# A change to a kernel

A Trainium2 kernel in raw Bass. Each change is traced through the code before it is run; then its result is given, and at the end why.

## The inputs

The reference program's inputs, by name, type and shape:

~~~text
L0_attn_x: float32 [8, 512, 256]
L0_attn_norm_w: float32 [256]
L0_attn_norm_b: float32 [256]
L0_attn_in_w: float32 [256, 1024]
L0_attn_in_b: float32 [1024]
L0_attn_conv_w: float32 [512, 4]
L0_attn_conv_b: float32 [512]
L0_attn_bc_w: float32 [512, 32]
L0_attn_bc_b: float32 [32]
L0_attn_dtr_w: float32 [512, 16]
L0_attn_dtr_b: float32 [16]
L0_attn_dt_w: float32 [16, 512]
L0_attn_dt_b: float32 [512]
L0_attn_out_w: float32 [512, 256]
L0_attn_out_b: float32 [256]
L0_ffn_wqkv: float32 [2, 256, 1536]
L0_ffn_q_scale: float32 [2, 64]
L0_ffn_k_scale: float32 [2, 64]
L0_ffn_wo: float32 [2, 512, 256]
L0_ffn_ln_g: float32 [2, 256]
L0_ffn_ln_b: float32 [2, 256]
L0_ffn_w1: float32 [2, 256, 1364]
L0_ffn_b1: float32 [2, 1364]
L0_ffn_w2: float32 [2, 682, 256]
L0_ffn_b2: float32 [2, 256]
L1_attn_Wq: float32 [256, 1024]
L1_attn_Wk: float32 [256, 1024]
L1_attn_Wv: float32 [256, 1024]
L1_attn_Wf: float32 [256, 1024]
L1_attn_Wb: float32 [256, 16]
L1_attn_A_log: float32 [16]
L1_attn_dt_bias: float32 [1024]
L1_attn_Wg: float32 [256, 1024]
L1_attn_bg: float32 [1024]
L1_attn_Wo: float32 [1024, 256]
L1_attn_norm_w: float32 [64]
L1_ffn_W1: float32 [1024, 256]
L1_ffn_W2: float32 [256, 1024]
L1_ffn_ln_g: float32 [256]
L1_ffn_ln_b: float32 [256]
L1_ffn_router_W: float32 [128, 256]
L1_ffn_router_b: float32 [128]
L1_ffn_raw_U: float32 [128, 256]
L1_ffn_raw_V: float32 [128, 256]
L1_ffn_gamma: float32 [1, 1, 256]
~~~

## The kernel

This version passes the check below. Parts that the changes do not touch are left out, as marked.

~~~python
from contextlib import ExitStack
import numpy as np
import concourse.bass as bass
from concourse import mybir
F32 = mybir.dt.float32
BF16 = mybir.dt.bfloat16
ACT = mybir.ActivationFunctionType
ALU = mybir.AluOpType
AX = mybir.AxisListType.X
P = 128
B, L, H = 8, 512, 256
NT = L // P
HC = H // P
LN_EPS = 1e-5
PART_ROWS = 65
INNER, NS, CONV, DTR = 512, 16, 4, 16
IC = INNER // P
DEPTH, NH, DH, WIN = 2, 8, 64, 128
FI = NH * DH
FC = FI // P
HID = int(H * 4 * 2 / 3)
UC = -(-HID // P)
LAST = HID - (UC - 1) * P
QK_SCALE = 8.0
LH, LD = 16, 64
KD = LH * LD
KC = KD // P
NB, FF, TOPK, TAU, UNIT_EPS = 128, 1024, 8, 10.0, 1e-6
FFC = FF // P
# ... lines 30 to 46 left out
    after = (i[None, :] > i[:, None]).astype(np.float32)
# ... lines 48 to 53 left out
CONST_AT = {}
# ... lines 55 to 60 left out
    def __init__(self, products, banks, filled, emptied):
        self.banks, self.filled_sem, self.emptied_sem = banks, filled, emptied
        self.place, self.by, self.nth, count = {}, [], [], {}
        for i, (key, engine) in enumerate(products):
            assert key not in self.place, key
            self.place[key] = i
            count[engine] = count.get(engine, 0) + 1
            self.by.append(engine)
            self.nth.append(count[engine])
    def bank(self, key):
        return self.banks[self.place[key] % len(self.banks)]
    def claim(self, pe, key):
        before = self.place[key] - len(self.banks)
        if before >= 0:
            pe.wait_ge(self.emptied_sem[self.by[before]], self.nth[before])
        return self.bank(key)
    def filled(self, eng, key):
        eng.wait_ge(self.filled_sem, self.place[key] + 1)
        return self.bank(key)
    def emptied(self, eng, key):
        i = self.place[key]
        eng.wait_ge(self.emptied_sem[self.by[i]], self.nth[i])
class Chain:
    def __init__(self, eng, sem):
        self.eng, self.sem, self.count = eng, sem, 0
    def __call__(self, instruction):
        self.count += 1
        instruction.then_inc(self.sem, 1)
        self.eng.wait_ge(self.sem, self.count)
def split3(ap, n):
    return ap.rearrange("p (a b) -> p a b", a=n)
def spread(column, shape):
    return column.unsqueeze(2).to_broadcast(shape)
def end_of_turn(eng, arrived, go):
    eng.drain().then_inc(arrived, 1)
    eng.wait_ge(go, 1)
    eng.sem_clear(go)
ATT = [(l, t) for l in range(DEPTH) for t in range(NT)]
PAIRS = FC
STEPS = [(n, c) for n in range(NS) for c in range(IC)]
FFN_ROWS = (3, 3)
PLACES = [(0, NT - 1, 1)] + [("ffn", 0, i) for i in range(FFN_ROWS[0])] + ["layer"] \
    + [(1, t, i) for t in range(NT) for i in range(2)] + [("ffn", 1, i) for i in range(FFN_ROWS[1])]
ROW_AT = {place: n for n, place in enumerate(PLACES)}
assert len(PLACES) == NS
def score_heads(p):
    return [4 * (p // 2) + 2 * i + p % 2 for i in range(2)]
# ... lines 108 to 130 left out
def ssm_products():
    out = [(("zT", c), "act") for c in range(HC)]
    out += [(("xb", f), "act") for f in range(IC)] + [(("z", f), "act") for f in range(IC)]
    out += [(("BCR",), "act")]
    out += [(("dt", c), "dve") for c in range(IC)] + [(("mean",), "dve")]
    for n in range(NS):
        out += [(("Brow", n), "act"), (("Crow", n), "dve")]
    return out + [(("ssm", i), "dve") for i in range(NT // 2)]
def stage_one(nc, w, mid, consts):
    with ExitStack() as ctx:
        def sb(name, shape, dt=F32):
            return ctx.enter_context(nc.sbuf_tensor("one_" + name, shape, dt))
        turn_sems = []
        def sem(name, per_turn=True):
            s = ctx.enter_context(nc.semaphore("one_" + name))
            if per_turn:
                turn_sems.append(s)
            return s
        ps = ctx.enter_context(nc.psum_tensor("one_ps", [P, 8, 512], F32))
# ... lines 150 to 220 left out
        FB = Banks(block_products(), [ps[:, i, :] for i in range(5)], sem("blk_filled"),
                   {"act": sem("blk_act_emptied"), "dve": sem("blk_dve_emptied")})
        MB = Banks(ssm_products(), [ps[:, 5 + i, :] for i in range(3)], sem("ssm_filled"),
# ... lines 224 to 254 left out
        def const(name):
            a, n = CONST_AT[name]
            return consts[:, a:a + n]
# ... lines 258 to 321 left out
        def _(pe):
            def mm(out, lhsT, rhs, first, last):
                return pe.matmul(out, lhsT, rhs, start=first, stop=last)
            def close(product, banks):
                product.then_inc(banks.filled_sem, 1)
            def turn(banks, key, source, n):
                bank = banks.claim(pe, key)
                for i in range(n):
                    last = pe.transpose(bank[:, i * P:(i + 1) * P], source(i), ident)
                close(last, banks)
            def ssm_inputs():
                pe.wait_ge(zn_ready, NT)
                for c in range(HC):
                    turn(MB, ("zT", c), lambda t: xs[:, t, c * P:(c + 1) * P], NT)
                MB.emptied(pe, ("zT", HC - 1))
                ssm_project("xb", 0)
            def ssm_project(name, first_chunk):
                for f in range(IC):
                    bank = MB.claim(pe, (name, f))
                    at = (first_chunk + f) * P
                    for c in range(HC):
                        last = mm(bank, in_w[:, c, at:at + P], zT[:, c, :], c == 0, c == HC - 1)
                    close(last, MB)
            def ssm_rows():
                pe.wait_ge(xa_ready, IC)
                bank = MB.claim(pe, ("BCR",))
                for c in range(IC):
                    last = mm(bank[0:64 + DTR, :], bcr_w[:, c, :], xa[:, c, :], c == 0, c == IC - 1)
                close(last, MB)
            def ssm_rates():
                MB.emptied(pe, ("BCR",))
                for c in range(IC):
                    bank = MB.claim(pe, ("dt", c))
                    close(mm(bank, dt_w[:, c * P:(c + 1) * P], bcr[:, 2, :], True, True), MB)
            def ssm_mean():
                bank = MB.claim(pe, ("mean",))
                pe.wait_ge(dt_ready, IC)
                for c in range(IC):
                    last = mm(bank[0:NS, :], mean_w[:], dt[:, c, :], c == 0, c == IC - 1)
                close(last, MB)
            def ssm_row(place):
                if place not in ROW_AT:
                    return
                n = ROW_AT[place]
                if n == 0:
                    pe.wait_ge(bc_split, 1)
                pick = pick3[:, n:n + 1].to_broadcast([64 + NS, P])
                for i, name in enumerate(("Brow", "Crow")):
                    bank = MB.claim(pe, (name, n))
                    close(mm(bank, pick, bc3[:, i, :], True, True), MB)
            def features(l, t):
                if l == 0:
                    pe.wait_ge(xn_ready, t + 1)
                else:
                    FB.emptied(pe, ("down", l - 1, t))
                turn(FB, ("hT", l, t), lambda c: xf[:, t, c * P:(c + 1) * P], HC)
            def project(l, t, names):
                FB.emptied(pe, ("hT", l, t))
                for name in names:
                    i = "qkv".index(name)
                    bank = FB.claim(pe, (name, l, t))
                    for c in range(HC):
                        last = mm(bank, hT[:, c * L + t * P:c * L + (t + 1) * P], wqkv[:, l, c, i * FI:(i + 1) * FI],
                                  c == 0, c == HC - 1)
                    close(last, FB)
            def turn_qk(l, t):
                g = l * NT + t
                for i, name in enumerate(("qT", "kT")):
                    pe.wait_ge(qk_ready, 2 * g + i + 1)
                    turn(FB, (name, l, t), lambda p: qk[:, i, p * P:(p + 1) * P], PAIRS)
            def scores(l, t):
                g = l * NT + t
                FB.emptied(pe, ("kT", l, t))
                if t == 0:
                    FB.emptied(pe, ("qT", l, t))
                for p in range(0, PAIRS, 2):
                    banks = [split3(FB.claim(pe, ("s", l, t, p + i)), 2) for i in range(2)]
                    lo = 0 if t else P
                    for bank in banks:
                        mm(bank[:, :, lo:], ident_bf[:],
                           window[:, lo:].unsqueeze(1).to_broadcast([P, 2, 2 * P - lo]), True, False)
                    for h in range(2):
                        for k in range(0 if t else 1, 2):
                            for i in range(2):
                                head = score_heads(p + i)[h]
                                rows = slice(i * DH, (i + 1) * DH)
                                last = mm(banks[i][:, h, k * P:(k + 1) * P], qT[rows, head // 2, :],
                                          kT[rows, (g + k - 1) % 2, head // 2, :], False, (h, k) == (1, 1))
                                if (h, k) == (1, 1):
                                    close(last, FB)
            def turn_p(l, t):
                g = l * NT + t
                for p in range(PAIRS):
                    bank = FB.claim(pe, ("pT", l, t, p)).rearrange("p (h k q) -> p h k q", h=2, k=2)
                    pe.wait_ge(p_ready, g * PAIRS + p + 1)
                    for h in range(2):
                        for k in range(0 if t else 1, 2):
                            last = pe.transpose(bank[:, h, k, :], sm[:, p, h, k * P:(k + 1) * P], ident)
                    close(last, FB)
            def attend(l, t):
                g = l * NT + t
                bank = FB.claim(pe, ("oT", l, t))
                FB.emptied(pe, ("v", l, t))
                FB.emptied(pe, ("pT", l, t, PAIRS - 1))
                for h in range(NH):
                    rows = slice(h % 2 * DH, (h % 2 + 1) * DH)
                    for k in range(0 if t else 1, 2):
                        last = mm(bank[rows, h // 2 * P:(h // 2 + 1) * P],
                                  vv[:, (g + k - 1) % 3, h * DH:(h + 1) * DH], pT[:, h, k, :],
                                  k == 0 or t == 0, k == 1)
                close(last, FB)
            def attend_out(l, t):
                bank = FB.claim(pe, ("wo", l, t))
                FB.emptied(pe, ("oT", l, t))
                for c in range(FC):
                    last = mm(bank[:, 0:H], oT[:, c, :], wo[:, l, c, :], c == 0, c == FC - 1)
                close(last, FB)
            def ffn_in(l, t):
                pe.wait_ge(n_ready, l * NT + t + 1)
                turn(FB, ("nT", l, t), lambda c: xs[:, t, c * P:(c + 1) * P], HC)
            def ffn_hidden(l, f):
                if f == 0:
                    FB.emptied(pe, ("nT", l, NT - 1))
                m = P if f < UC - 1 else LAST
                for name, at in (("gate", HID), ("up", 0)):
                    bank = FB.claim(pe, (name, l, f))
                    for c in range(HC):
                        last = mm(bank[0:m, :], w1[:, l, c, at + f * P:at + f * P + m], hT_write[:, c, :],
                                  c == 0, c == HC - 1)
                    close(last, FB)
            def ffn_down(l, t):
                FB.emptied(pe, ("up", l, UC - 1))
                bank = FB.claim(pe, ("down", l, t))
                for f in range(UC):
                    m = P if f < UC - 1 else LAST + 1
                    last = mm(bank[:, 0:H], u[0:m, f, t * P:(t + 1) * P], w2[0:m, l, f, :], f == 0, f == UC - 1)
                close(last, FB)
            def ssm_out():
                pe.wait_ge(gated_ready, IC)
                for i in range(NT // 2):
                    bank = MB.claim(pe, ("ssm", i))
                    for t in (2 * i, 2 * i + 1):
                        out = bank[:, (t % 2) * H:(t % 2 + 1) * H]
                        for c in range(IC):
                            mm(out, y[:, c, t * P:(t + 1) * P], out_w[:, c, :], c == 0, False)
                        last = mm(out, ones[:], out_b[:], False, True)
                    close(last, MB)
            pe.wait_ge(wload, 16 * len(weight_loads))
            pe.wait_ge(setup, 1)
            with pe.Fori(0, B):
                for t in range(NT):
                    features(0, t)
                project(0, 0, "qkv")
                ssm_inputs()
                for l in range(DEPTH):
                    turn_qk(l, 0)
                    for t in range(NT):
                        scores(l, t)
                        ssm_row((l, t, 0))
                        if t + 1 < NT:
                            project(l, t + 1, "qkv")
                        if (l, t) == (0, 2):
                            ssm_rates()
                        if (l, t) == (0, 3):
                            ssm_mean()
                        turn_p(l, t)
                        ssm_row((l, t, 1))
                        attend(l, t)
                        if (l, t) == (0, 1):
                            ssm_project("z", IC)
                        if t + 1 < NT:
                            turn_qk(l, t + 1)
                        attend_out(l, t)
                        if (l, t) == (0, 1):
                            ssm_rows()
                    for t in range(NT - 1):
                        ffn_in(l, t)
                    ffn_in(l, NT - 1)
                    for f in range(UC):
                        if f % 2 == 0:
                            ssm_row(("ffn", l, f // 2))
                        ffn_hidden(l, f)
                    if l + 1 < DEPTH:
                        n = l + 1
                        ffn_down(l, 0)
                        ffn_down(l, 1)
                        features(n, 0)
                        ffn_down(l, 2)
                        project(n, 0, "qk")
                        ffn_down(l, 3)
                        project(n, 0, "v")
                        for t in range(1, NT):
                            features(n, t)
                        ssm_row("layer")
                    else:
                        for t in range(NT):
                            ffn_down(l, t)
                        ssm_out()
                end_of_turn(pe, arrived, go["pe"])
        @block.scalar
        def _(act):
            def run(out, src, func, **kw):
                return nc.scalar.activation(out, src, func, **kw)
            def free(instruction, banks):
                instruction.then_inc(banks.emptied_sem["act"], 1)
            def ssm_inputs():
                for c in range(HC):
                    free(run(zT[:, c, :], MB.filled(act, ("zT", c)), ACT.Identity,
                             scale=cols["norm_w"][:, c:c + 1], bias=cols["norm_b"][:, c:c + 1]), MB)
                for f in range(IC):
                    free(run(xb[:, f, CONV - 1:], MB.filled(act, ("xb", f)), ACT.Identity,
                             bias=cols["in_b"][:, f:f + 1]), MB)
            def conv_silus():
                for f in range(IC):
                    act.wait_ge(conv_ready, (CONV - 1) * IC + f + 1)
                    run(xa[:, f, :], y[:, f, :], ACT.Silu).then_inc(xa_ready, 1)
            def gate_silus():
                for f in range(IC):
                    free(run(xb[:, f, CONV - 1:], MB.filled(act, ("z", f)), ACT.Silu,
                             bias=cols["in_b"][:, IC + f:IC + f + 1]), MB)
            def ssm_rows():
                bank = MB.filled(act, ("BCR",))
                for i in range(3):
                    last = run(bcr[:, i, :], bank[32 * i:32 * i + NS, :], ACT.Identity,
                               bias=small_b[32 * i:32 * i + NS, :])
                free(last, MB)
            def ssm_rates():
                for c in range(IC):
                    MB.emptied(act, ("dt", c))
                    run(dt[:, c, :], dt[:, c, :], ACT.Exp).then_inc(e_ready, 1)
                for c in range(IC):
                    act.wait_ge(e_ready, c + 1)
                    run(dt[:, c, :], dt[:, c, :], ACT.Ln, bias=one[:]).then_inc(sp_ready, 1)
            def take_row(place):
                if place not in ROW_AT:
                    return
                n = ROW_AT[place]
                src = MB.filled(act, ("Brow", n))
                if n >= 2:
                    act.wait_ge(bx_ready, IC * (n - 1))
                free(run(brow[:, n % 2, :], src, ACT.Copy), MB)
            def decays(place, half=None):
                if place not in ROW_AT:
                    return
                n = ROW_AT[place]
                for c in range(IC) if half is None else range(2 * half, 2 * half + 2):
                    i = n * IC + c
                    if i == 0:
                        act.wait_ge(dt_ready, IC)
                    if i >= 4:
                        act.wait_ge(scanned, i - 3)
                    run(decay[:, i % 4, :], dt[:, c, :], ACT.Exp, scale=-(n + 1.0)).then_inc(decay_ready, 1)
            def features(l, t):
                src = FB.filled(act, ("hT", l, t))[:, 0:HC * P]
                free(run(hT_write[:, :, t * P:(t + 1) * P], split3(src, HC), ACT.Copy), FB)
            def square(l, t, i):
                g = l * NT + t
                bank = FB.filled(act, ("qk"[i], l, t))
                if 2 * g + i >= 1:
                    act.wait_ge(ssq_ready, 2 * g + i)
                if t == 0 and l and i == 0:
                    FB.emptied(act, ("up", l - 1, UC - 1))
                run(sq, bank, ACT.Square).then_inc(sq_ready, 1)
            def values(l, t):
                free(run(vv[:, (l * NT + t) % 3, :], FB.filled(act, ("v", l, t)), ACT.Copy), FB)
            def turned_qk(l, t):
                for key, dst in ((("qT", l, t), qT[:]), (("kT", l, t), kT[:, (l * NT + t) % 2])):
                    free(run(dst, split3(FB.filled(act, key), PAIRS), ACT.Copy), FB)
            def attention(l, t):
                g = l * NT + t
                lo = 0 if t else P
                def exps(p):
                    act.wait_ge(smax_ready, g * PAIRS + p + 1)
                    bank = split3(FB.filled(act, ("s", l, t, p)), 2)
                    if g:
                        FB.filled(act, ("pT",) + ATT[g - 1] + (p,))
                    for h in range(2):
                        last = run(sm[:, p, h, lo:2 * P], bank[:, h, lo:], ACT.Exp, bias=nmax[:, p, h:h + 1],
                                   accum_out=rsum[:, p, h:h + 1])
                    free(last, FB)
                def take(p):
                    src = FB.filled(act, ("pT", l, t, p)).rearrange("p (h k q) -> p h k q", h=2, k=2)
                    k = 0 if t else 1
                    first, last = score_heads(p)
                    free(run(pT[:, first:last + 1:2, k:2, :], src[:, :, k:2, :], ACT.Copy), FB)
                decays((l, t, 0))
                for p in range(PAIRS):
                    exps(p)
                    if p == 1:
                        take_row((l, t, 0))
                if t + 1 < NT:
                    square(l, t + 1, 0)
                    values(l, t + 1)
                take(0)
                take(1)
                if t + 1 < NT:
                    square(l, t + 1, 1)
                take(2)
                take(3)
                if (l, t) == (0, 1):
                    conv_silus()
                take_row((l, t, 1))
                decays((l, t, 1), 0)
                free(run(oT[:], split3(FB.filled(act, ("oT", l, t)), FC), ACT.Copy), FB)
                decays((l, t, 1), 1)
                if (l, t) == (0, 1):
                    gate_silus()
                if t + 1 < NT:
                    turned_qk(l, t + 1)
                if (l, t) == (0, 1):
                    ssm_rows()
                if (l, t) == (0, 2):
                    ssm_rates()
            def ffn_features(l, t):
                src = FB.filled(act, ("nT", l, t))
                for c in range(HC):
                    at = l * HC + c
                    last = run(hT_write[:, c, t * P:(t + 1) * P], src[:, c * P:(c + 1) * P], ACT.Identity,
                               scale=cols["ln_g"][:, at:at + 1], bias=cols["ln_b"][:, at:at + 1])
                free(last, FB)
            def ffn_gates(l):
                for f in range(UC):
                    m = P if f < UC - 1 else LAST
                    at = (2 * l + 1) * UC + f
                    if f % 2 == 0:
                        take_row(("ffn", l, f // 2))
                        decays(("ffn", l, f // 2))
                    src = FB.filled(act, ("gate", l, f))
                    if f >= 2:
                        FB.emptied(act, ("up", l, f - 2))
                    free(run(gl[0:m, f % 2, :], src[0:m, :], ACT.Gelu, bias=cols["b1"][0:m, at:at + 1]), FB)
            act.wait_ge(wload, 16 * len(weight_loads))
            act.wait_ge(setup, 1)
            with act.Fori(0, B):
                for t in range(NT):
                    features(0, t)
                square(0, 0, 0)
                square(0, 0, 1)
                values(0, 0)
                ssm_inputs()
                turned_qk(0, 0)
                for l in range(DEPTH):
                    for t in range(NT):
                        attention(l, t)
                    for t in range(NT - 1):
                        ffn_features(l, t)
                    ffn_features(l, NT - 1)
                    ffn_gates(l)
                    if l + 1 < DEPTH:
                        n = l + 1
                        features(n, 0)
                        square(n, 0, 0)
                        square(n, 0, 1)
                        values(n, 0)
                        for t in range(1, NT):
                            features(n, t)
                        take_row("layer")
                        decays("layer")
                        turned_qk(n, 0)
                end_of_turn(act, arrived, go["act"])
        @block.vector
        def _(dve):
            chain = Chain(dve, dve_chain)
            norms = [0]
            def tt(out, a, b, op):
                return nc.vector.tensor_tensor(out, a, b, op)
            def norm(src, dst, signal, tiles=range(NT)):
                cut = slice(tiles[0], tiles[-1] + 1)
                for t in tiles:
                    last = nc.vector.bn_stats(stat[:, t, :], src[:, t, :])
                chain(last)
                for t in tiles:
                    last = nc.vector.bn_aggr(mv[:, t, :], stat[:, t, :])
                chain(last)
                nc.vector.tensor_scalar(var[:, cut], mv[:, cut, 1], LN_EPS, None, ALU.add).then_inc(var_ready, 1)
                norms[0] += 1
                dve.wait_ge(rstd_ready, norms[0])
                for t in tiles:
                    nc.vector.tensor_scalar(dst[:, t, :], src[:, t, :], mv[:, t, 0:1], rstd[:, t:t + 1],
                                            ALU.subtract, ALU.mult).then_inc(signal, 1)
            def convolve(*taps):
                for k in taps:
                    for f in range(IC):
                        if k == 0:
                            MB.emptied(dve, ("xb", f))
                            ins = nc.vector.tensor_scalar(y[:, f, :], xb[:, f, 0:L], conv_w[:, f, 0:1],
                                                          cols["conv_b"][:, f:f + 1], ALU.mult, ALU.add)
                        else:
                            dve.wait_ge(conv_ready, (k - 1) * IC + f + 1)
                            ins = nc.vector.scalar_tensor_tensor(
                                out=y[:, f, :], in0=xb[:, f, k:k + L], scalar=conv_w[:, f, k:k + 1],
                                in1=y[:, f, :], op0=ALU.mult, op1=ALU.add)
                        ins.then_inc(conv_ready, 1)
            def rate_inputs():
                for c in range(IC):
                    nc.vector.tensor_scalar(dt[:, c, :], MB.filled(dve, ("dt", c)), cols["dt_b"][:, c:c + 1],
                                            20.0, ALU.add, ALU.min).then_inc(MB.emptied_sem["dve"], 1)
            def clip_rates():
                for c in range(IC):
                    dve.wait_ge(sp_ready, c + 1)
                    nc.vector.tensor_scalar(dt[:, c, :], dt[:, c, :], 0.001, 0.1, ALU.max, ALU.min)\
                        .then_inc(dt_ready, 1)
            def split_rows():
                MB.emptied(dve, ("BCR",))
                tt(bcr[:, 0, :], bcr[:, 0, :], MB.filled(dve, ("mean",))[0:NS, :], ALU.mult)\
                    .then_inc(MB.emptied_sem["dve"], 1)
                MB.emptied(dve, ("mean",))
                rows = bcr[:, 0:2, :]
                chain(nc.vector.tensor_copy(bc3[0:NS], rows))
                chain(tt(left, rows, bc3[0:NS], ALU.subtract))
                chain(nc.vector.tensor_copy(rounded, left))
                nc.vector.tensor_copy(bc3[32:32 + NS], rounded)
                tt(bc3[64:64 + NS], left, rounded, ALU.subtract).then_inc(bc_split, 1)
            def scans(place, halves=(0, 1)):
                if place not in ROW_AT:
                    return
                for half in halves:
                    first = ROW_AT[place] * IC + 2 * half
                    pair = (first, first + 1)
                    for i in pair:
                        dve.wait_ge(decay_ready, i + 1)
                        dve.wait_ge(bx_ready, i + 1)
                        s = st[:, i % 4, :]
                        nc.vector.tensor_tensor_scan(s, decay[:, i % 4, :], s, 0.0, ALU.mult, ALU.add)\
                            .then_inc(scanned, 1)
                    for i in pair:
                        n, c = STEPS[i]
                        crow = MB.filled(dve, ("Crow", n))
                        dve.wait_ge(scanned, i + 1)
                        dst = y[:, c, :] if n == 0 else st[:, i % 4, :]
                        ins = tt(dst, st[:, i % 4, :], crow, ALU.mult)
                        ins.then_inc(MB.emptied_sem["dve"] if c == IC - 1 else hc_ready, 1)
            def rotate(l, t):
                g = l * NT + t
                for i, name in enumerate("qk"):
                    bank = FB.filled(dve, (name, l, t))
                    if g:
                        FB.filled(dve, (name + "T",) + ATT[g - 1])
                    heads = bank.rearrange("p (h d) -> p h d", h=NH)
                    swapped = bank.rearrange("p (h s d) -> p h s d", h=NH, s=2)[:, :, ::-1, :]
                    cos = rope[:, l, 2 * i, t, :].unsqueeze(1).to_broadcast([P, NH, DH])
                    sin = split3(rope[:, l, 2 * i + 1, t, :], 2).unsqueeze(1).to_broadcast([P, NH, 2, DH // 2])
                    rows = qk[:, i, :].rearrange("p (h d) -> p h d", h=NH)
                    dve.wait_ge(sq_ready, 2 * g + i + 1)
                    tt(rows, heads, cos, ALU.mult)
                    tt(turned.rearrange("p (h s d) -> p h s d", h=NH, s=2), swapped, sin, ALU.mult)\
                        .then_inc(FB.emptied_sem["dve"], 1)
                    nc.vector.reduce_sum(ssq[:, i, :], sq.rearrange("p (h d) -> p h d", h=NH), AX)\
                        .then_inc(ssq_ready, 1)
                    FB.emptied(dve, (name, l, t))
                    chain(tt(qk[:, i, :], qk[:, i, :], turned, ALU.add))
            def normalize(l, t):
                g = l * NT + t
                for i in range(2):
                    rows = qk[:, i, :].rearrange("p (h d) -> p h d", h=NH)
                    dve.wait_ge(rnorm_ready, 2 * g + i + 1)
                    tt(rows, rows, spread(rnorm[:, i, :], [P, NH, DH]), ALU.mult).then_inc(qk_ready, 1)
            def attention(l, t):
                g = l * NT + t
                lo = 0 if t else P
                for p in range(PAIRS):
                    bank = split3(FB.filled(dve, ("s", l, t, p)), 2)
                    nc.vector.tensor_reduce(nmax[:, p, :], bank[:, :, lo:], AX, ALU.max, negate=True)\
                        .then_inc(smax_ready, 1)
                if (l, t) == (0, 0):
                    convolve(0)
                if (l, t) == (0, 3):
                    clip_rates()
                for p in range(PAIRS):
                    FB.emptied(dve, ("s", l, t, p))
                    chain(nc.vector.reciprocal(rsum[:, p, :], rsum[:, p, :]))
                    s = sm[:, p, :, lo:2 * P]
                    tt(s, s, spread(rsum[:, p, :], [P, 2, 2 * P - lo]), ALU.mult).then_inc(p_ready, 1)
                if (l, t) == (0, 1):
                    convolve(3)
                if (l, t) == (0, 2):
                    rate_inputs()
                if (l, t) == (0, 3):
                    split_rows()
                if t + 1 < NT:
                    rotate(l, t + 1)
                if (l, t) == (0, 0):
                    convolve(1)
                scans((l, t, 0), (0,))
                if t + 1 < NT:
                    normalize(l, t + 1)
                if (l, t) == (0, 0):
                    convolve(2)
                scans((l, t, 0), (1,))
                if t == NT - 1:
                    ffn_norm(l, range(NT - 1))
                    add_rows(("wo", l, t), t)
                scans((l, t, 1), (0,))
                if t < NT - 1:
                    add_rows(("wo", l, t), t)
                scans((l, t, 1), (1,))
            def add_rows(key, t):
                tt(xf[:, t, :], xf[:, t, :], FB.filled(dve, key)[:, 0:H], ALU.add)\
                    .then_inc(FB.emptied_sem["dve"], 1)
            def ffn_norm(l, tiles):
                for t in tiles:
                    dve.wait_ge(shifted[l][t], 16 * 3)
                norm(xs, xs, n_ready, tiles)
            def hidden(l, f):
                m = P if f < UC - 1 else LAST
                at = 2 * l * UC + f
                bank = FB.filled(dve, ("up", l, f))
                FB.emptied(dve, ("gate", l, f))
                nc.vector.scalar_tensor_tensor(
                    out=u[0:m, f, :], in0=bank[0:m, :], scalar=cols["b1"][0:m, at:at + 1],
                    in1=gl[0:m, f % 2, :], op0=ALU.add, op1=ALU.mult).then_inc(FB.emptied_sem["dve"], 1)
            def add_ssm():
                for i in range(NT // 2):
                    pair = slice(2 * i, 2 * i + 2)
                    FB.emptied(dve, ("down", DEPTH - 1, 2 * i + 1))
                    tt(xf[:, pair, :], xf[:, pair, :], split3(MB.filled(dve, ("ssm", i)), 2), ALU.add)\
                        .then_inc(MB.emptied_sem["dve"], 1)
            dve.memset(xb[:], 0.0)
            dve.memset(hT[:], 0.0)
            dve.memset(hid[32:64, (UC - 1) * L:UC * L], 1.0)
            dve.memset(zeros[:], 0.0)
            for part in range(2):
                dve.memset(bcr_w[:, :, 32 * part + NS:32 * (part + 1)], 0.0)
            prepare = Chain(dve, setup_chain)
            prepare(dve.memset(bc3[:], 0.0))
            prepare(dve.memset(pick3[:], 0.0))
            dve.memset(ones[:], 1.0)
            dve.memset(one[:], 1.0)
            dve.memset(neghalf[:], -0.5)
            dve.memset(mean_w[:], 1.0 / INNER)
            dve.wait_ge(wload, 16 * len(weight_loads))
            nc.vector.tensor_copy(window[:], window_table)
            nc.vector.tensor_copy(ident_bf[:], ident)
            for i in range(3):
                nc.vector.tensor_copy(pick3[32 * i:32 * i + NS, :], ident[0:NS, 0:NS])
            table = rope_table.rearrange("p (k t d) -> p k t d", k=4, t=NT)
            for l in range(DEPTH):
                for i in range(2):
                    s = scales[:, i, l, :]
                    flip = split3(s, 2)[:, ::-1, :]
                    tt(rope[:, l, 2 * i], table[:, 2 * i], s.unsqueeze(1).to_broadcast([P, NT, DH]), ALU.mult)
                    for t in range(NT):
                        ins = tt(split3(rope[:, l, 2 * i + 1, t], 2), split3(table[:, 2 * i + 1, t], 2), flip,
                                 ALU.mult)
            ins.then_inc(setup, 1)
            dve.wait_ge(setup, 1)
            with dve.Fori(0, B):
                chain.count = norms[0] = 0
                dve.wait_ge(x_loaded, 16)
                norm(xs, xf, xn_ready)
                dve.wait_ge(xn_ready, NT)
                norm(xf, xs, zn_ready)
                rotate(0, 0)
                normalize(0, 0)
                for l in range(DEPTH):
                    for t in range(NT):
                        attention(l, t)
                    ffn_norm(l, range(NT - 1, NT))
                    for f in range(UC):
                        if f % 2 == 0:
                            scans(("ffn", l, f // 2), (0,))
                        hidden(l, f)
                        if f % 2 == 0:
                            scans(("ffn", l, f // 2), (1,))
                        if l and f == 3:
                            dve.wait_ge(x_again, 16)
                            chain(tt(xf[:], xf[:], xs[:], ALU.add))
                    if l == 0:
                        add_rows(("down", l, 0), 0)
                        add_rows(("down", l, 1), 1)
                        add_rows(("down", l, 2), 2)
                        rotate(1, 0)
                        add_rows(("down", l, 3), 3)
                        normalize(1, 0)
                        scans("layer")
                    else:
                        for t in range(NT):
                            add_rows(("down", l, t), t)
                        add_ssm()
                end_of_turn(dve, arrived, go["dve"])
        @block.gpsimd
        def _(pool):
            norms, tiles = [0], [0]
            def inverse_roots(first=0, last=NT):
                norms[0] += 1
                pool.wait_ge(var_ready, norms[0])
                nc.gpsimd.tensor_tensor(rstd[:, first:last], var[:, first:last], neghalf[:, first:last], ALU.pow)\
                    .then_inc(rstd_ready, 1)
            def inverse_norms(g):
                for i in range(2):
                    pool.wait_ge(ssq_ready, 2 * g + i + 1)
                    nc.gpsimd.tensor_scalar(ssq[:, i, :], ssq[:, i, :], 1e-24, None, ALU.max)\
                        .then_inc(pool_chain, 1)
                    pool.wait_ge(pool_chain, 2 * g + i + 1)
                    nc.gpsimd.tensor_tensor(rnorm[:, i, :], ssq[:, i, :], neghalf[:], ALU.pow)\
                        .then_inc(rnorm_ready, 1)
            def inputs(j):
                for i in (2 * j, 2 * j + 1):
                    n, c = STEPS[i]
                    MB.emptied(pool, ("Brow", n))
                    if i >= 4 + IC:
                        pool.wait_ge(y_added, i - 4 - IC + 1)
                    nc.gpsimd.tensor_tensor(st[:, i % 4, :], brow[:, n % 2, :], xa[:, c, :], ALU.mult)\
                        .then_inc(bx_ready, 1)
            def product_ready(i):
                n, c = STEPS[i]
                if c == IC - 1:
                    MB.emptied(pool, ("Crow", n))
                else:
                    pool.wait_ge(hc_ready, n * (IC - 1) + c + 1)
            def sums(j):
                for i in (2 * j, 2 * j + 1):
                    n, c = STEPS[i]
                    product_ready(i)
                    if n == 0:
                        continue
                    if n >= 2:
                        pool.wait_ge(y_added, i - 2 * IC + 1)
                    nc.gpsimd.tensor_tensor(y[:, c, :], y[:, c, :], st[:, i % 4, :], ALU.add).then_inc(y_added, 1)
            def row_inputs(place, half):
                if place in ROW_AT:
                    inputs(2 * ROW_AT[place] + half)
            def row_sums(place, half):
                if place in ROW_AT:
                    sums(2 * ROW_AT[place] + half)
            pool.wait_ge(setup, 1)
            with pool.Fori(0, B):
                norms[0] = 0
                inverse_roots()
                inverse_roots()
                inverse_norms(0)
                for l in range(DEPTH):
                    for t in range(NT):
                        row_inputs((l, t, 0), 0)
                        row_inputs((l, t, 0), 1)
                        if t + 1 < NT:
                            inverse_norms(l * NT + t + 1)
                        row_sums((l, t, 0), 0)
                        row_inputs((l, t, 1), 0)
                        row_sums((l, t, 0), 1)
                        if t == NT - 1:
                            inverse_roots(0, NT - 1)
                        row_inputs((l, t, 1), 1)
                        row_sums((l, t, 1), 0)
                        row_sums((l, t, 1), 1)
                    inverse_roots(NT - 1, NT)
                    for i in range(FFN_ROWS[l]):
                        for half in range(2):
                            row_inputs(("ffn", l, i), half)
                        for half in range(2):
                            row_sums(("ffn", l, i), half)
                    if l == 0:
                        inverse_norms(NT)
                        for half in range(2):
                            row_inputs("layer", half)
                        for half in range(2):
                            row_sums("layer", half)
                pool.wait_ge(y_added, (NS - 1) * IC)
                for f in range(IC):
                    MB.emptied(pool, ("z", f))
                    nc.gpsimd.tensor_tensor(y[:, f, :], y[:, f, :], xb[:, f, CONV - 1:], ALU.mult)\
                        .then_inc(gated_ready, 1)
                end_of_turn(pool, arrived, go["pool"])
QUAD = 4
HALF = KD // 2
def score_quad(j):
    return [2 * (QUAD * (j // 2) + i) + j % 2 for i in range(QUAD)]
def mixer_products():
    out = [(("xT", c), "act") for c in range(HC)] + [(("nT", c), "act") for c in range(HC)]
    out += [(("r",), "dve")] + [(("q", f), "act") for f in range(KC)]
    out += [(("beta",), "act"), (("hl",), "dve"), (("nq",), "dve")]
    out += [(("h", f), "act") for f in range(FFC)] + [(("hzT",), "act")]
    def keys_values(t):
        return [((name, t, i), "act") for name in "kv" for i in range(2)]
    def finish(t):
        return [(("oT", t, i), "act") for i in range(2)] + [(("y", t), "dve")]
    out += keys_values(0)
    for t in range(NT):
        out += [(("kT", t, i), "act") for i in range(2)]
        out += [(("s", t, j), "dve") for j in range(LH // QUAD)]
        out += [((name, t, i), "act") for name in "fg" for i in range(2)]
        out += keys_values(t + 1) if t + 1 < NT else []
# ... lines 1004 to 1007 left out
def stage_two(nc, w, mid, result, consts):
    with ExitStack() as ctx:
        def sb(name, shape, dt=F32):
            return ctx.enter_context(nc.sbuf_tensor("two_" + name, shape, dt))
        turn_sems = []
        def sem(name, per_turn=True):
            s = ctx.enter_context(nc.semaphore("two_" + name))
            if per_turn:
                turn_sems.append(s)
            return s
        ps = ctx.enter_context(nc.psum_tensor("two_ps", [P, 8, 512], F32))
# ... lines 1019 to 1021 left out
        def const(name):
            a, n = CONST_AT[name]
            return cst[:, a - first:a - first + n]
# ... lines 1025 to 1088 left out
        BK = Banks(mixer_products(), [ps[:, i, :] for i in range(8)], sem("filled"),
# ... lines 1090 to 1118 left out
        def wide(name):
            return w[name].rearrange("(c p) n -> p c n", p=P)
# ... lines 1121 to 1137 left out
        LOADED = 16 * len(weight_loads)
# ... lines 1139 to 1159 left out
            def mm(out, lhsT, rhs, first, last):
                return pe.matmul(out, lhsT, rhs, start=first, stop=last)
            def close(product):
                product.then_inc(BK.filled_sem, 1)
            def turn(key, source, n):
                bank = BK.claim(pe, key)
                for i in range(n):
                    last = pe.transpose(bank[:, i * P:(i + 1) * P], source(i), ident)
                close(last)
            def columns(name, weights, src, n):
                for f in range(n):
                    bank = BK.claim(pe, (name, f))
                    for c in range(HC):
                        last = mm(bank, weights[:, c, f * P:(f + 1) * P], src[:, c, :], c == 0, c == HC - 1)
                    close(last)
            def token_rows(key, t, weights, bias=None):
                bank = BK.claim(pe, key)
                for c in range(HC):
                    last = mm(bank, xT[:, c, t * P:(t + 1) * P], weights[:, c, :], c == 0,
                              c == HC - 1 and bias is None)
                if bias is not None:
                    last = mm(bank, ones[:], bias, False, True)
                close(last)
            def routing():
                BK.emptied(pe, ("nT", HC - 1))
                bank = BK.claim(pe, ("r",))
                for t in range(NT):
                    at = slice(t * P, (t + 1) * P)
                    for c in range(HC):
                        mm(bank[:, at], nT[:, c, at], router[:, c, :], c == 0, False)
                    last = mm(bank[:, at], ones[:], bias3[:, 2 * KD:], False, True)
                close(last)
# ... lines 1192 to 1211 left out
            def keys_values(t):
                for name, weights in (("k", wk), ("v", wv)):
                    for i in range(2):
                        token_rows((name, t, i), t, weights[:, :, i * HALF:(i + 1) * HALF])
            def finish(t):
                pe.wait_ge(o_ready, t + 1)
                for i in range(2):
                    turn(("oT", t, i), lambda c: o[:, (4 * i + c) * P:(4 * i + c + 1) * P], 4)
                bank = BK.claim(pe, ("y", t))[:, 0:H]
                at = slice(t * P, (t + 1) * P)
                BK.emptied(pe, ("oT", t, 1))
                for f in range(FFC):
                    mm(bank, big[:, f, at], w2t[:, f, :], f == 0, False)
                for c in range(KC):
                    mm(bank, oT[:, c, :], wo[:, c, :], False, False)
                close(mm(bank, hzT[:, at], vbasis[:], False, True))
# ... lines 1228 to 1296 left out
            def run(out, src, func, **kw):
                return nc.scalar.activation(out, src, func, **kw)
            def take(dst, key, func, **kw):
                src = BK.filled(act, key)
                if len(dst.shape) == 3:
                    src = src[:, 0:dst.shape[1] * dst.shape[2]].rearrange("p (a b) -> p a b", a=dst.shape[1])
                run(dst, src, func, **kw).then_inc(BK.emptied_sem["act"], 1)
            def keys_values(t):
                if t >= 2:
                    BK.filled(act, ("u", t - 2, 1))
                for name, dst in (("k", k), ("v", v)):
                    for i in range(2):
                        take(dst[:, t % 2, i * HALF:(i + 1) * HALF], (name, t, i), ACT.Silu)
            def finish(t):
                if t:
                    BK.filled(act, ("y", t - 1))
                for i in range(2):
                    take(oT[:, 4 * i:4 * i + 4, :], ("oT", t, i), ACT.Copy)
# ... lines 1315 to 1370 left out
            def tt(out, a, b, op):
                return nc.vector.tensor_tensor(out, a, b, op)
            def by_head(ap):
                return ap.rearrange("p (h d) -> p h d", d=LD)
# ... lines 1375 to 1411 left out
            def add_result(t):
                tt(xi[:, t, :], xi[:, t, :], BK.filled(dve, ("y", t))[:, 0:H], ALU.add)\
                    .then_inc(BK.emptied_sem["dve"], 1)
            def output_sums(t):
                dve.wait_ge(osq_ready, t + 1)
                nc.vector.reduce_sum(on[:], by_head(sqs[:]), AX).then_inc(osum_ready, 1)
            def output_norm(t):
                dve.wait_ge(gated, t + 1)
                dve.wait_ge(on_ready, t + 1)
                tt(by_head(o[:]), by_head(o[:]), spread(on[:], [P, LH, LD]), ALU.mult).then_inc(o_ready, 1)
# ... lines 1422 to 1507 left out
            def tt(out, a, b, op):
                return nc.gpsimd.tensor_tensor(out, a, b, op)
            def by_head(ap):
                return ap.rearrange("p (h d) -> p h d", d=LD)
            def inverse_roots():
                norms[0] += 1
                pool.wait_ge(var_ready, norms[0])
                tt(rstd[:], var[:], neghalf[:, 0:NT], ALU.pow).then_inc(rstd_ready, 1)
            def output_squares(t):
                BK.emptied(pool, ("o", t, 1))
                tt(sqs[:], o[:], o[:], ALU.mult).then_inc(osq_ready, 1)
            def output_gates(t):
                pool.wait_ge(osq_ready, t + 1)
                BK.emptied(pool, ("g", t, 1))
                tt(o[:], o[:], gate[:], ALU.mult).then_inc(gated, 1)
                pool.wait_ge(osum_ready, t + 1)
                steps(nc.gpsimd.tensor_scalar(on[:], on[:], 1.0 / LD, 1e-5, ALU.mult, ALU.add))
                tt(on[:], on[:], neghalf[:, 0:LH], ALU.pow).then_inc(on_ready, 1)
# ... lines 1526 to 1567 left out
def kernel(**inputs):
# ... lines 1569 to 1572 left out
    def given(name, value):
        a = np.ascontiguousarray(value)
        arrays[f"in_{name}"] = a
        aps[name] = nc.dram_tensor(f"in_{name}", a.shape, mybir.dt.from_np(a.dtype), kind="ExternalInput").ap()
# ... lines 1577 to 1583 left out
    mid = nc.dram_tensor("mid", (B, L, H), F32, kind="Internal").ap()
    result = nc.dram_tensor("result", (B, L, H), F32, kind="ExternalOutput").ap()
# ... lines 1586 to 1590 left out
~~~

## The check

Each version is built for the chip and then run in the instruction-level simulator with its race detector on. The run must end, and the outputs must be finite and agree with the reference within bounds. A version can fail by a data race, a semaphore race, a deadlock, NaN or inf, wrong values, a read of memory that it has not written, or a refusal by the build. The simulator fills memory that was never written with NaN and refuses most reads of bytes that still belong to an earlier tile.

## Change 1, to the kernel above

~~~diff
--- before.py
+++ after.py
@@ -480,11 +480,11 @@
                         ssm_row((l, t, 0))
                         if t + 1 < NT:
                             project(l, t + 1, "qkv")
-                        if (l, t) == (0, 2):
-                            ssm_rates()
                         if (l, t) == (0, 3):
                             ssm_mean()
                         turn_p(l, t)
+                        if (l, t) == (0, 2):
+                            ssm_rates()
                         ssm_row((l, t, 1))
                         attend(l, t)
                         if (l, t) == (0, 1):
@@ -497,10 +497,11 @@
                     for t in range(NT - 1):
                         ffn_in(l, t)
                     ffn_in(l, NT - 1)
+                    ssm_row(("ffn", l, 0))
                     for f in range(UC):
-                        if f % 2 == 0:
-                            ssm_row(("ffn", l, f // 2))
                         ffn_hidden(l, f)
+                        if f % 2:
+                            ssm_row(("ffn", l, (f + 1) // 2))
                     if l + 1 < DEPTH:
                         n = l + 1
                         ffn_down(l, 0)
@@ -604,7 +605,6 @@
                     k = 0 if t else 1
                     first, last = score_heads(p)
                     free(run(pT[:, first:last + 1:2, k:2, :], src[:, :, k:2, :], ACT.Copy), FB)
-                decays((l, t, 0))
                 for p in range(PAIRS):
                     exps(p)
                     if p == 1:
@@ -614,6 +614,7 @@
                     values(l, t + 1)
                 take(0)
                 take(1)
+                decays((l, t, 0))
                 if t + 1 < NT:
                     square(l, t + 1, 1)
                 take(2)
@@ -643,13 +644,13 @@
                 for f in range(UC):
                     m = P if f < UC - 1 else LAST
                     at = (2 * l + 1) * UC + f
-                    if f % 2 == 0:
-                        take_row(("ffn", l, f // 2))
-                        decays(("ffn", l, f // 2))
                     src = FB.filled(act, ("gate", l, f))
                     if f >= 2:
                         FB.emptied(act, ("up", l, f - 2))
                     free(run(gl[0:m, f % 2, :], src[0:m, :], ACT.Gelu, bias=cols["b1"][0:m, at:at + 1]), FB)
+                    if f % 2:
+                        take_row(("ffn", l, (f + 1) // 2))
+                        decays(("ffn", l, (f + 1) // 2))
             act.wait_ge(wload, 16 * len(weight_loads))
             act.wait_ge(setup, 1)
             with act.Fori(0, B):
@@ -666,6 +667,8 @@
                     for t in range(NT - 1):
                         ffn_features(l, t)
                     ffn_features(l, NT - 1)
+                    take_row(("ffn", l, 0))
+                    decays(("ffn", l, 0))
                     ffn_gates(l)
                     if l + 1 < DEPTH:
                         n = l + 1
@@ -792,14 +795,14 @@
                     chain(nc.vector.reciprocal(rsum[:, p, :], rsum[:, p, :]))
                     s = sm[:, p, :, lo:2 * P]
                     tt(s, s, spread(rsum[:, p, :], [P, 2, 2 * P - lo]), ALU.mult).then_inc(p_ready, 1)
+                if (l, t) == (0, 3):
+                    split_rows()
+                if t + 1 < NT:
+                    rotate(l, t + 1)
                 if (l, t) == (0, 1):
                     convolve(3)
                 if (l, t) == (0, 2):
                     rate_inputs()
-                if (l, t) == (0, 3):
-                    split_rows()
-                if t + 1 < NT:
-                    rotate(l, t + 1)
                 if (l, t) == (0, 0):
                     convolve(1)
                 scans((l, t, 0), (0,))
@@ -877,12 +880,10 @@
                     for t in range(NT):
                         attention(l, t)
                     ffn_norm(l, range(NT - 1, NT))
+                    scans(("ffn", l, 0), (0,))
                     for f in range(UC):
-                        if f % 2 == 0:
-                            scans(("ffn", l, f // 2), (0,))
                         hidden(l, f)
-                        if f % 2 == 0:
-                            scans(("ffn", l, f // 2), (1,))
+                        scans(("ffn", l, (f + 1) // 2), (1 - f % 2,))
                         if l and f == 3:
                             dve.wait_ge(x_again, 16)
                             chain(tt(xf[:], xf[:], xs[:], ALU.add))
~~~

### Trace

1. Hunks in diff order.
 - PE `ssm_rates()` at (0,2) moves from before to after `turn_p(0,2)`: MB banks `dt` 0..3, `bcr`.
 - PE FFN rows: row 0 goes before the `f` loop, the others after odd `f`: MB `Brow`, `Crow`.
 - ACT `decays((l,t,0))` moves from before the `exps` to after `take(1)`: `decay`, `scanned`, `decay_ready`.
 - ACT FFN `take_row`/`decays` follow the gelu of odd `f`; row 0 goes before `ffn_gates`: `brow`, `decay`.
 - DVE `split_rows` and `rotate` now precede `convolve(3)` and `rate_inputs`: `qk`, `turned`, `ssq`, `y`, `dt`.
 - DVE FFN scans are rewritten around `hidden(l, f)` in the same order (`st`, `scanned`, `hc_ready`); only the `x_again` addition moves, to after the f=3 scan.

2. Are the new row indices complete? HID = int(256*4*2/3) = 682, UC = 6, LAST = 42. PE and ACT produce row 0, then (f+1)//2 at f = 1, 3, 5, which is 1, 2, 3. `("ffn", l, 3)` is not in `ROW_AT` (`FFN_ROWS` is 3), so all three helpers return. DVE does row 0 half 0, then f=0: (0, half 1), f=1: (1, half 0), f=2: (1, half 1), f=3: (2, half 0), f=4: (2, half 1), f=5: row 3, nothing. Each half runs once, in order, and the argument `(1 - f % 2,)` is a tuple. Totals are unchanged: `scanned` 64, `decay_ready` 64, `hc_ready` 48.

3. Does any Banks order change? MB places are zT 0-1, xb 2-5, z 6-9, BCR 10, dt 11-14, mean 15, Brow n = 16+2n, Crow n = 17+2n. PE still closes BCR at (0,1), dt at (0,2), mean at (0,3), then row 0 at (0,3,1). DVE still empties dt, mean, then the Crows; ACT still empties z, BCR, then the Brows. No two FB calls swap on any engine: the pieces `rotate` passes, `convolve(3)` and `rate_inputs`, touch only MB. `block_products` is left out, but each engine's own FB sequence stays as it was. The semaphore values thus keep naming the same products.

4. Can PE `ssm_rates` and DVE `rotate(0,3)` wait on each other? `dt` 3 (place 14) claims the bank of `dt` 0 (place 11), emptied by `rate_inputs`, now after `rotate(0,3)`. That rotate waits for `sq_ready` 7 and 8 (g = 3). Value 7 comes from `square(0,3,0)` after the exps. Value 8 comes from `square(0,3,1)` after `take(0)` and `take(1)`, which need pT 0 and 1 from `turn_p(0,2)`. PE now issues all of `turn_p` before `ssm_rates`, so ACT can reach that square.

5. Could `turn_p(0,2)` itself need the later DVE work? It needs `p_ready`, incremented before `rotate`, and FB claims. If pT 2 or pT 3 reuses the q or k bank, rotate empties it: q needs square 0, and k needs square 1, which needs only pT 0 and 1. The `ssq_ready` 7 that square 1 waits for comes from rotate's i=0 half. No MB wait lies in this path. The two moves belong together and leave no cycle. The remaining dt claims wait for z2, z3 and BCR, which ACT emptied at (0,1).

6. Does (0,1) close? DVE runs `rotate(0,2)` then `convolve(3)`. ACT `conv_silus` waits for `conv_ready` 13..16 after `take(3)`; the squares that rotate needs are earlier on ACT. `convolve(3)` still waits `(k - 1) * IC + f + 1` = 9..12 for each earlier tap. ACT overwrites `xb` in `gate_silus` only after all four waits to 16, so tap 3's reads are complete. z3 (place 9) claims z0's bank, emptied by `gate_silus`; ACT first needs the oT product, which PE closes before `ssm_project("z", IC)`. Closed.

7. What reads `dt` after the move? `rate_inputs` waits `MB.filled`; ACT Exp waits `MB.emptied(act, ("dt", c))`, Ln waits `e_ready`, `clip_rates` waits `sp_ready`, PE mean waits `dt_ready` 4. ACT does `ssm_rates` after `turned_qk(0,3)`, whose `qk_ready` needs DVE `normalize(0,3)`, itself after `rate_inputs`. The four dt matmuls come before PE's `attend(0,2)` and `turn_qk(0,3)`, and `rate_inputs` can empty them as above. Ordered and live. `split_rows` writes `bcr` only after `MB.filled(dve, ("mean",))`, a product that PE closes after the dt matmuls that read `bcr[:, 2, :]`.

8. Can late `decays((l,t,0))` stall square 1? For (1,0,0), n = 5, i = 20..23 waits `scanned` 17..20, the "layer" row. DVE runs `scans("layer")` before attention(1,0). For (1,1,0), n = 7, waits 25..28, scans of (1,0,1), finished at the end of DVE attention(1,0). For (1,3,0), n = 11, waits 41..44, from (1,2,1). All are earlier DVE instructions, fed by earlier decays and Pool inputs. DVE wants the new `decay_ready` only after `rotate`, while ACT does decays before square 1 without needing rotate to end. Slot i%4 is safe because `scanned` ≥ i-3 means scan i-4 completed.

9. Pool side at those places: `row_inputs((l,t,0))` needs `take_row((l,t,0))`, still at p == 1, then `inverse_norms` needs `ssq_ready`. The previous row's sums are before both, and its Crow was emptied in the previous attention. No new edge closes a cycle.

10. FFN trips, l = 0. Row 0 is n = 1: ACT decays i = 4..7 wait `scanned` 1..4, done at (0,3,1). DVE half 0, `hidden(0)`, half 1 give `scanned` 8. After gelu 1, ACT takes n = 2: Brow 2 was filled after PE's hidden(1), `bx_ready` ≥ 4 holds, and decays 8..11 wait `scanned` 5..8, needing only gate 0 and up 0. PE Crow 2 (place 21) reuses Brow 1 (18), taken before the gates. Pool i = 8 waits `y_added` 1 from its own row-1 sums, fed by Crow 1, emptied after `hidden(0)`. Middle trip, n = 3 after f=3: decays wait 9..12; row 2's half 1 follows `hidden(2)`, whose gate is already issued. Gelu 2 waits for up 0, and gelu 3 for up 1, both before the corresponding scans block anything.

11. Last row, l = 1, n = 15, i = 60..63: `bx_ready` 56 for the brow slot (row 13 inputs), `scanned` 57..60 for decay, and DVE halves after `hidden(3)` and `hidden(4)`. Brow 15 (place 46) reuses Crow 13 (43), emptied after `hidden(0)`. Pool sums for row 15 reach `y_added` 60 = (NS-1)*IC before the gating. The `x_again` addition stands after the f=3 scan on DVE and touches only `xf` and `xs`.

12. Were protections lost on the same engine? The Trainium skill's VectorE page warns that DRAIN does not make a read after a write safe. The reordered DVE bodies keep their own waits: `chain`, `sq_ready`, `FB.emptied`, `conv_ready`, `dve.wait_ge(scanned, i + 1)`. The `dve_chain` counts keep their order, since neither `convolve` nor `rate_inputs` uses `chain`. SBUF allocations and any aliases are in left-out lines. No operand, shape or bank changed, so the build has nothing new to refuse.

13. Weighing: no fault was found. The riskiest new order is DVE `rotate(0,3)` before `rate_inputs` against PE's dt 3 claim; it is closed by `turn_p(l, t)` now standing before `ssm_rates()`. The riskiest access is the ACT write of `decay[:, i % 4, :]` at its new place, closed by `act.wait_ge(scanned, i - 3)`. The forecast is that the version passes, with the left-out lines as the remaining doubt.

Verdict before the run: it passes the check (chance of passing: 93 in 100).

### Result

The version passed the check.

## Why change 1 passed

A near version deadlocked:

~~~text
DeadlockException: Deadlock detected!
simulate(): machine quiescent with 22 timeline(s) still parked — deadlock:
  core 0 I-117: parked on SemWait { wait: SyncWait { sync_type: semaphore, id: 110, ant_name: Some("one_blk_dve_emptied"), wait_mode: sem_ge_imm, wait_value: Some(11), wait_reg: None }, receive_overhead_ns: 0 }
  core 0 I-1456: parked on SemWait { wait: SyncWait { sync_type: semaphore, id: 108, ant_name: Some("one_blk_filled"), wait_mode: sem_ge_imm, wait_value: Some(47), wait_reg: None }, receive_overhead_ns: 8 }
[cut]
~~~

From that version to this one:

~~~diff
--- before.py
+++ after.py
@@ -481,9 +481,9 @@
                         if t + 1 < NT:
                             project(l, t + 1, "qkv")
-                        if (l, t) == (0, 2):
-                            ssm_rates()
                         if (l, t) == (0, 3):
                             ssm_mean()
                         turn_p(l, t)
+                        if (l, t) == (0, 2):
+                            ssm_rates()
                         ssm_row((l, t, 1))
                         attend(l, t)
~~~

The easiest place to break is layer 0, tile 2. MB has three banks, so `("dt", 3)` at place 14 claims the bank of `("dt", 0)` at place 11, which only `rate_inputs` empties. DVE now runs `rotate(l, t + 1)` before `rate_inputs()`. That rotate waits for `sq_ready` 8, from `square(l, t + 1, 1)`, which ACT issues after `take(0)` and `take(1)`. Those need the pT banks filled by `turn_p`.

The line that keeps it live is `turn_p(l, t)` standing before `ssm_rates()` on PE. In the near version PE enters `ssm_rates()` first and waits at the `dt` 3 claim. `turn_p` is never reached, ACT stops at its takes, DVE stops in `rotate`, and `rate_inputs` never runs: a cycle of PE, ACT and DVE.

The message reports a quiescent machine and, uncut, a wait on `one_blk_filled` for 47. That is likely ACT in `take(0)`; `block_products` is left out and the line names no engine, so the pairing is not proved. The wait on `one_blk_dve_emptied` for 11 is not placed. In the kernel before the change, `rate_inputs()` stood before `rotate`, so the early `ssm_rates()` was harmless. The deciding rule comes from the code: `claim` on MB, which has three banks, waits for the product three places earlier, and each engine meets its waits in the order written.

On a chip. No chip run of this version is shown, and a pass in the simulator leaves that open.

The trace in hindsight. The forecast was right. Steps 4 and 5 decided it: the `dt` 3 claim on `dt` 0's bank, `sq_ready` 8 behind `take(1)`, and the two moves belonging together, which the near version's deadlock bears out. Step 9 is false where it says of the previous row "its Crow was emptied in the previous attention": for (1, 0, 0) the previous row is n = 4, emptied in `scans("layer")`. The order still holds, since that call precedes `attention(1, 0)` on DVE. The other places and counts agree with the code on recount. Step 3 on FB, and step 12 on SBUF aliases, leaned on left-out lines; the pass settles both for the simulator only.

To carry over. When a consumer that frees a bank is moved behind other work on its engine, follow that work's waits back to the producer, and check that the producer issues what they need before it claims the bank again.
